# A change to a kernel

A Trainium2 kernel in raw Bass. Each change is traced through the code before it is run; then its result is given, and at the end why.

## The inputs

From the reference program:

~~~python
kernel_name = 'mk_flamingo_gated_d1_seqx_r8_6c934b'
~~~

The reference program's inputs, by name, type and shape:

~~~text
x: float32 [16, 128, 256]
ctx_2048: float32 [16, 128, 256]
mask_Bx1x2048_fk1: float32 [16, 1, 256]
g_xattn: float32 [1]
g_ffn: float32 [1]
L0_xattn_Wq: float32 [128, 128]
L0_xattn_bq: float32 [128]
L0_xattn_Wk: float32 [128, 128]
L0_xattn_bk: float32 [128]
L0_xattn_Wv: float32 [128, 128]
L0_xattn_bv: float32 [128]
L0_ffn_W_gate: float32 [16, 256]
L0_ffn_W_qkv: float32 [768, 256]
~~~

## The kernel

This version passes the check below. Parts that the changes do not touch are left out, as marked.

~~~python
import struct
from contextlib import ExitStack
import concourse.bass as bass
from concourse import mybir
F32 = mybir.dt.float32
BF16 = mybir.dt.bfloat16
ALU = mybir.AluOpType
ACT = mybir.ActivationFunctionType
AX = mybir.AxisListType
P = 128
LEVELS = 3
MAX_LEVELS = 2
# ... lines 13 to 15 left out
PAIRS = [(0, 0), (1, 0), (2, 0), (0, 1), (1, 1), (0, 2)]
Q_RUNS = [(0, 0, 3), (3, 0, 2), (5, 0, 1)]
K_RUNS = [(0, 0, 3), (3, 1, 2), (5, 2, 1)]
MAX_ROW = 96
ROWS = MAX_ROW + MAX_LEVELS
HALF = 64
RING = 4
LAG = 11
V_RING = 6
DMA = 16
class Batch:
    def __init__(self, c):
        self.c = c
    def __add__(self, n):
        return Batch(self.c + n)
    def times(self, f, extra=0):
        return f * self.c + extra
    def uses(self, f, extra=0, ring=2):
        return f * (self.c // ring) + extra
    @property
    def index(self):
        return self.c
    def slot(self, ring=2):
        return self.c % ring
def reached(eng, semaphore, b, per_batch, extra=0):
    if b.times(per_batch, extra) > 0:
        eng.wait_ge(semaphore, b.times(per_batch, extra))
class Chain:
    def __init__(self, eng, sem):
        self.eng, self.sem, self.n = eng, sem, 0
# ... lines 46 to 49 left out
    def passed(self, mark):
        self.eng.wait_ge(self.sem, mark)
    def __call__(self, instruction):
        self.passed(self.mark(instruction))
def flamingo_kernel(nc, x, ctx_in, mask, g_xattn, g_ffn, Wq, bq, Wk, bk, Wv, bv, W_gate, W_qkv, out):
    B, T, C = x.shape
    H = W_gate.shape[0]
    DX = T // H
# ... lines 58 to 60 left out
    HP = H // 2
    NP = len(PAIRS)
    ROWS_X = DX * DX
    MAX_X = ROWS_X - MAX_LEVELS
    AUG, FREE = NP, NP + 1
    assert T == P and C == PT * P and ROWS_X == HALF and NP * DF == MAX_ROW
    assert NP + MAX_LEVELS == DX and HP == DX and P == 2 * DX * HP
    assert P // GROUPS >= 2 * DX + 2 and H == GROUPS * GROUPS
    XATTN_SCALE = float(DX) ** -0.5
    FFN_SCALE = float(DF) ** -0.5
    aug_pairs = nc.dram_tensor("aug_pairs", (B, 2, 2, DX, C), BF16).ap()
    qf_levels = nc.dram_tensor("qf_levels", (B, LEVELS, DF, H, T), BF16).ap()
    with ExitStack() as stack:
# ... lines 74 to 83 left out
        def bank_outputs(b):
            return BANK_PV if b.c == B - 1 else BANK_D
        def bank_back(b):
            return BANK_B if b.c == B - 1 else BANK_D
# ... lines 88 to 95 left out
        wqkv_rows = sb("wqkv_rows", [P, 3 * C // P, C])
        wgate_rows = sb("wgate_rows", [H, C])
# ... lines 98 to 104 left out
        mask_rows = sb("mask_rows", [B * PT, P])
        mask_col = sb("mask_col", [P, B * PT])
        mask_gate = sb("mask_gate", [P, B * PT])
        mask_b = sb("mask_b", [B, C])
        aug_f = sb("aug_f", [B, 2, C])
        aug_r = sb("aug_r", [B, 2, C])
        aug_levels = sb("aug_levels", [B, 2, LEVELS, C], BF16)
        wfT = sb("wfT", [P, PT, 3 * C + H])
        xs = sb("xs", [P, B, C])
        ctx = sb("ctx", [P, RING, C])
        mask_all = sb("mask_all", [P, RING, C])
        stats = sb("stats", [P, RING, 6])
        meanvar = sb("meanvar", [P, RING, 2])
        rstd = sb("rstd", [P, RING, 1])
        xn = sb("xn", [P, C])
        qk_raw = sb("qk_raw", [P, 2, C])
        qk_f = sb("qk_f", [P, 2, C])
        qk_rest = sb("qk_rest", [P, 2, C])
        qk_levels = sb("qk_levels", [P, 2, 2, LEVELS, C], BF16)
        v_sum = sb("v_sum", [P, PT, P])
        v_cols = sb("v_cols", [P, V_RING, PT, H, 32])
        stacks = sb("stacks", [P, RING, 2, HP, C], BF16)
        qf_stack = sb("qf_stack", [ROWS, RING, H, T], BF16)
        aug_last = sb("aug_last", [B, 2, MAX_LEVELS, C], BF16)
        zero_col = sb("zero_col", [P, 1])
        neg_max = sb("neg_max", [P, 2, 2, HP * PT])
        max_levels = sb("max_levels", [P, 2, MAX_LEVELS, HP * PT], BF16)
        max_rows = sb("max_rows", [MAX_LEVELS * H * PT, P], BF16)
        probs = sb("probs", [P, 2, GROUPS, PT * C])
        pv_out = sb("pv_out", [P, 2 * C])
        recip = sb("recip", [P, 32])
        recip_g = sb("recip_g", [P, 32])
        attn_t = sb("attn_t", [P, PT, P])
        stats_f = sb("stats_f", [P, 6])
        meanvar_f = sb("meanvar_f", [P, 2])
        rstd_f = sb("rstd_f", [P, 1])
        xn_f = sb("xn_f", [P, C])
        xnT = sb("xnT", [P, PT, T])
        qf_f = sb("qf_f", [P, PT * T])
        qf_rest = sb("qf_rest", [P, PT * T])
        qf_lev = sb("qf_lev", [P, LEVELS, PT * T], BF16)
        neg_logit = sb("neg_logit", [P, H])
        top_neg = sb("top_neg", [P, 1])
        gate_e = sb("gate_e", [P, H])
        gate_sum = sb("gate_sum", [P, 2])
        rank = sb("rank", [P, H])
        rank_top = sb("rank_top", [P, 1])
        kv_sel = sb("kv_sel", [P, 2, DF, H])
        kv_one = sb("kv_one", [P, 2, DF])
        kf_rest = sb("kf_rest", [P, 2, DF])
        kf_rows = sb("kf_rows", [P, ROWS], BF16)
        vf_cols = sb("vf_cols", [P, RING, P // GROUPS])
        kf_stack = sb("kf_stack", [ROWS, RING, T], BF16)
        neg_max_f = sb("neg_max_f", [P, H])
        maxf_levels = sb("maxf_levels", [P, MAX_LEVELS * H], BF16)
        maxf_rows = sb("maxf_rows", [MAX_LEVELS * H, P], BF16)
        probs_f = sb("probs_f", [P, 2, H * T])
        pvf_out = sb("pvf_out", [P, BANK])
        recip_f = sb("recip_f", [P, H])
        y_f = sb("y_f", [P, C])
        S = {}
        for name in (
            "weights_in bias_in gates_in bv_in maskrow_in mask_in qkv_in "
            "const_ready pool_chain dve_chain last_ready stack_clear stack_clear_v causal_ready w_transposed w_copied "
            "wf_transposed wf_copied "
            "bias_ordered bias_mm bias_copied tanh_done aug_ready maskT_mm maskcol_ready aug_written vcols_zero vcols_clear zero_ready vcols_ready "
            "norm_stats rstd_ready xn_ready qk_mm v_mm qk_copied v_added qk_masked qk_high qk_resid qk_mid qk_low v_ready "
            "scores_max max_taken max_split maxT_mm maxT_copied scores_exp exp_done pv_done pv_copied "
            "outT_mm attn_normed attnT_mm x_updated "
            "f_stats f_rstd f_xn f_xnT_mm f_xnT f_kg_mm f_v_mm f_q_mm f_logit_in f_logit f_gate_e f_k_selected f_v_selected f_q_copied f_q_high f_q_resid f_q_mid "
            "f_q_low f_kT_in f_kT_mm f_kT f_scores_max f_max_taken f_max_split f_maxT_mm f_maxT_copied f_scores_exp "
            "f_exp_done f_masked f_pv_done f_pv_copied f_outT_mm f_y_ready f_out_ready"
        ).split():
            S[name] = sem(name)
        in_loaded = [sem(f"in_loaded{i}") for i in range(RING)]
        x_loaded = [sem(f"x_loaded{i}") for i in range(2 * RING)]
        stack_in = [sem(f"stack_in{i}") for i in range(RING)]
        max_in = [sem(f"max_in{i}") for i in range(2)]
        f_levels_out = [sem(f"f_levels_out{i}") for i in range(2)]
        f_stack_in = [sem(f"f_stack_in{i}") for i in range(2)]
        f_max_in = [sem(f"f_max_in{i}") for i in range(2)]
        out_written = sem("out_written")
        MAX_COLS = MAX_LEVELS * HP * PT
        AUG_DMAS = 2 * LEVELS + 1
        PAIR_DMAS = 2 * NP
        def aug_dmas(b):
            return 4 if b.c < 2 else 2
        def stack_due(b):
            return sum(PAIR_DMAS + aug_dmas(Batch(c)) for c in range(b.slot(RING), b.c + 1, RING)) * DMA
        TWO_ONES = struct.unpack("<f", struct.pack("<HH", 0x3F80, 0x3F80))[0]
        def clear_stack(eng, n, signal):
            for side, value in enumerate((0.0, TWO_ONES)):
                eng.memset(stacks[:, n, side].rearrange("p h c -> p (h c)").bitcast(F32), value).then_inc(signal, 1)
        def schedule(cross_step, causal_step):
            for s in range(-3, B + 2):
                cross_step(Batch(s))
            for s in range(1, B + 1):
                causal_step(Batch(s))
        def entering(s):
            return [s + 3] if live(s + 3) else []
        JOIN = B + 1
        def place(s, h):
            return s.c - JOIN, h
        def moments_due(s):
            if s.c == -3:
                return [Batch(1), Batch(2)]
            return [s + 5] if live(s + 5) else []
# ... lines 212 to 217 stand in the diff
            return 0 <= b.c < B
        def lagged(s, n, lag, per_batch):
            return (s + -1, n - lag + per_batch) if n < lag else (s, n - lag)
        def fill_pairs(eng, b, side, level):
            for n in range(NP):
                if PAIRS[n][side] == level:
                    eng.dma_start(stacks[n:P:DX, b.slot(RING), side], qk_levels[:, b.slot(), side, level, :])\
                        .then_inc(stack_in[b.slot(RING)], DMA)
        def fill_aug(eng, b):
            for side in range(2):
                if aug_dmas(b) == 2:
                    eng.dma_start(stacks[AUG:P:DX, b.slot(RING), side],
                                  aug_pairs[b.index][side].rearrange("r d c -> (r d) c").unsqueeze(1)
                                  .to_broadcast([2 * DX, HP, C])).then_inc(stack_in[b.slot(RING)], DMA)
                else:
                    for par in range(2):
                        eng.dma_start(stacks[par * HALF + AUG:(par + 1) * HALF:DX, b.slot(RING), side],
                                      aug_pairs[b.index][side, 0].unsqueeze(1).to_broadcast([DX, HP, C]))\
                            .then_inc(stack_in[b.slot(RING)], DMA)
        def stack_cleared(eng, b):
            if b.c in (0, 3):
# ... lines 239 to 244 stand in the diff
            def load_x(b):
                sp.dma_start(xs[:, b, :], x[b]).then_inc(x_loaded[b % (2 * RING)], DMA)
            load_x(0)
            sp.dma_start(ctx[:, 0, :], ctx_in[0]).then_inc(in_loaded[0], DMA)
            sp.dma_start(mask_all[:, 0, :], mask[0].to_broadcast([P, C])).then_inc(in_loaded[0], DMA)
            sp.dma_start(mask_b[:, :], mask.rearrange("b a c -> (b a) c")).then_inc(S["mask_in"], DMA)
            sp.dma_start(mask_rows[:, :], mask.rearrange("b a (t p) -> (b a t) p", p=P)).then_inc(S["maskrow_in"], DMA)
            sp.dma_start(bv_all[:, :], bv.rearrange("(a n) -> a n", a=1).to_broadcast([P, P])).then_inc(S["bv_in"], DMA)
            load_x(1)
            sp.dma_start(ctx[:, 1, :], ctx_in[1]).then_inc(in_loaded[1], DMA)
            sp.dma_start(mask_all[:, 1, :], mask[1].to_broadcast([P, C])).then_inc(in_loaded[1], DMA)
            load_x(2)
            for n, v in enumerate((g_xattn, g_ffn)):
                sp.dma_start(gates_in[:, n:n + 1], v.rearrange("(a n) -> a n", a=1).to_broadcast([P, 1]))\
                    .then_inc(S["gates_in"], DMA)
            load_x(3)
            sp.dma_start(ctx[:, 2, :], ctx_in[2]).then_inc(in_loaded[2], DMA)
# ... lines 262 to 276 stand in the diff
                reached(sp, S["v_mm"], b, 1, 1 - RING)
                reached(sp, S["qk_masked"], b, 1, 1 - RING)
                sp.dma_start(ctx[:, b.slot(RING), :], ctx_in[b.index]).then_inc(in_loaded[b.slot(RING)], DMA)
                sp.dma_start(mask_all[:, b.slot(RING), :], mask[b.index].to_broadcast([P, C]))\
                    .then_inc(in_loaded[b.slot(RING)], DMA)
                if b.c == 3:
                    load_x(4)
                if b.c + 2 < B:
                    load_x(b.c + 2)
# ... lines 286 to 292 stand in the diff
                sp.wait_ge(S["qk_high"], b.times(2, 2))
                for side in own:
                    fill_pairs(sp, b, side, 0)
                if b.c == 0:
                    sp.wait_ge(S["aug_written"], AUG_DMAS * DMA)
                if b.c == 2:
                    sp.wait_ge(S["aug_written"], 2 * AUG_DMAS * DMA)
                fill_aug(sp, b)
                sp.wait_ge(S["qk_mid"], b.times(2, 2))
                for side in own:
                    fill_pairs(sp, b, side, 1)
# ... lines 304 to 333 stand in the diff
                if not live(b):
                    return
                sp.wait_ge(S["f_q_low"], b.times(1, 1))
                for t in range(PT):
                    n = DF // PT
                    sp.dma_start(qf_levels[b.index][:, t * n:(t + 1) * n].rearrange("l d h c -> (d h) l c"),
                                 qf_lev[:, :, t * T:(t + 1) * T]).then_inc(f_levels_out[b.slot()], DMA)
            def load_f_stack(b):
                if not live(b):
                    return
                sp.wait_ge(f_levels_out[b.slot()], b.uses(PT * DMA, PT * DMA))
                for pair, level, n in Q_RUNS:
                    sp.dma_start(qf_stack[pair * DF:(pair + n) * DF, b.slot(RING), :, :],
                                 qf_levels[b.index][level:level + n].rearrange("l d h c -> (l d) h c"))\
                        .then_inc(f_stack_in[b.slot()], DMA)
            def load_f_max(b):
                if not live(b):
                    return
                sp.wait_ge(S["f_maxT_copied"], b.times(1, 1))
                sp.dma_start(qf_stack[MAX_ROW:ROWS, b.slot(RING), :, :], maxf_rows[:, :])\
                    .then_inc(f_max_in[b.slot()], DMA)
            def store(b):
                if not live(b):
                    return
                sp.wait_ge(S["f_out_ready"], b.times(1, 1))
                sp.dma_start(out[b.index], xs[:, b.index, :]).then_inc(out_written, DMA)
            def causal_step(s):
                load_f_stack(s + 2)
                load_f_max(s + 1)
                write_f_levels(s + 3)
                store(s + -1)
            schedule(cross_step, causal_step)
            for i in range(2):
                sp.wait_ge(f_levels_out[i], B // 2 * PT * DMA)
            sp.wait_ge(S["aug_written"], 2 * AUG_DMAS * DMA)
            sp.wait_ge(out_written, B * DMA)
        @block.gpsimd
        def _(pool):
            chain = Chain(pool, S["pool_chain"])
            chain(nc.gpsimd.memset(ident[:, :], 0.0))
            chain(nc.gpsimd.affine_select(out=ident[:, :], in_=ident[:, :], compare_op=ALU.not_equal, fill=1.0, base=0,
                                          pattern=[[-1, P]], channel_multiplier=1))
            nc.gpsimd.tensor_copy(ident_bf[:, :], ident[:, :]).then_inc(S["const_ready"], 1)
            nc.gpsimd.memset(ones_row[:, :], 1.0).then_inc(S["const_ready"], 1)
            chain(nc.gpsimd.memset(half_power[:, :], -0.5))
            nc.gpsimd.memset(zero_col[:, :], 0.0).then_inc(S["zero_ready"], 1)
            chain(nc.gpsimd.memset(aug_last[:, :, :, :], 0.0))
            nc.gpsimd.memset(aug_last[:, 1, 1, :], 1.0).then_inc(S["last_ready"], 2)
            clear_stack(nc.gpsimd, 1, S["stack_clear"])
            def inverse_std(r, mv, ready, signal, b):
                pool.wait_ge(ready, b.times(1, 1))
                chain(nc.gpsimd.tensor_scalar(r, mv[:, 1:2], EPS, None, ALU.add))
                nc.gpsimd.tensor_tensor(r, r, half_power[:, :], ALU.pow).then_inc(signal, 1)
            def place_values(b):
                pool.wait_ge(S["v_added"], b.times(1, 1))
                if b.c == 0:
                    pool.wait_ge(S["maskcol_ready"], 1)
                if b.c < V_RING:
                    if b.c < 2:
                        pool.wait_ge(S["vcols_zero"], b.c + 1)
                    else:
                        pool.wait_ge(S["vcols_clear"], b.c - 1)
                    for slot in range(2):
                        view = v_cols[:, b.c, :, :, :].rearrange("p t (r s j) x -> p (t r) s j x", s=2, j=GROUPS)
                        nc.gpsimd.memset(view[:, :, slot, :, 2 * DX + slot:2 * DX + slot + 1], 1.0)\
                            .then_inc(S["vcols_ready"], 1)
                    pool.wait_ge(S["vcols_ready"], 2 * b.c + 2)
                reached(pool, S["pv_done"], b, 4, 4 - 4 * V_RING)
                for t in range(PT):
                    for slot in range(2):
                        dst = v_cols[:, b.slot(V_RING), t, :, :].rearrange("p (r s j) x -> p r s j x", s=2, j=GROUPS)
                        src = v_sum[:, t, :].rearrange("p (r s j d) -> p r s j d", s=2, j=GROUPS, d=DX)
                        col = mask_col[:, bass.ds(b.times(PT, t), 1)]
                        last = nc.gpsimd.tensor_tensor(
                            dst[:, :, slot, :, slot * DX:(slot + 1) * DX], src[:, :, slot, :, :],
                            col.unsqueeze(2).unsqueeze(3).to_broadcast([P, 2, GROUPS, DX]), ALU.mult)
                last.then_inc(S["v_ready"], 1)
            def fill_causal():
                chain(nc.gpsimd.memset(causal_bf[:, :], 0.0))
                chain(nc.gpsimd.affine_select(out=causal_bf[:, :], in_=causal_bf[:, :], compare_op=ALU.is_ge, fill=-1e30,
                                              base=0, pattern=[[-1, P]], channel_multiplier=1))
                chain(nc.gpsimd.memset(vf_cols[:, :, :], 0.0))
                chain(nc.gpsimd.memset(vf_cols[:, :, DF:DF + 1], 1.0))
                for h in range(H):
                    nc.gpsimd.memset(first_head[:, h:h + 1], float(H - h))
                nc.gpsimd.memset(kf_rows[:, :], 1.0).then_inc(S["causal_ready"], 1)
            def cross_step(s):
                if s.c == -3:
                    inverse_std(rstd[:, 0, :], meanvar[:, 0, :], S["norm_stats"], S["rstd_ready"], Batch(0))
                    clear_stack(nc.gpsimd, 2, S["stack_clear"])
                if s.c == -1:
                    fill_causal()
                for new in entering(s):
                    levels = qk_levels[:, new.slot()]
                    pool.wait_ge(S["qk_copied"], new.times(2, 2))
                    pool.wait_ge(in_loaded[new.slot(RING)], new.uses(2 * DMA, 2 * DMA, RING))
                    nc.gpsimd.tensor_tensor(qk_f[:, :, :], qk_raw[:, :, :],
                                            mask_all[:, new.slot(RING), :].unsqueeze(1).to_broadcast([P, 2, C]),
# ... lines 432 to 434 left out
                    pool.wait_ge(S["qk_high"], new.times(2, 2))
# ... lines 436 to 441 left out
                    pool.wait_ge(S["qk_mid"], new.times(2, 2))
                    nc.gpsimd.tensor_tensor(levels[:, :, 2, :], qk_rest[:, :, :], levels[:, :, 1, :], ALU.subtract)\
                        .then_inc(S["qk_low"], 1)
# ... lines 445 to 478 left out
        def _(pe):
# ... lines 480 to 485 left out
            pe.wait_ge(S["bias_ordered"], 2)
            for n in range(2):
                last = mm(psum[:, BANK_B, n:n + 1], bias_perm[0:1, n, :], ones_row[0:1, 0:1], start=True, stop=True)
            last.then_inc(S["bias_mm"], 1)
            pe.wait_ge(S["w_copied"], 3)
            def turn_mask():
                pe.wait_ge(S["maskrow_in"], DMA)
                nc.tensor.transpose(psum[:, bank_max[0], 0:B * PT], mask_rows[:, :], ident[0:B * PT, 0:B * PT])\
                    .then_inc(S["maskT_mm"], 1)
            def project_k(b, turned):
                if live(turned):
                    pe.wait_ge(S["maxT_copied"], turned.times(1, 1))
# ... lines 498 to 501 left out
            def project_q(b, turned):
                pe.wait_ge(S["xn_ready"], b.times(1, 1))
                if turned:
                    pe.wait_ge(S["maxT_copied"], turned.times(1, 1))
# ... lines 506 to 520 left out
            def max_scores(b, h, t):
                first = h % 2 * HALF
                last = mm(psum[:, bank_max[b.times(H, h) % len(bank_max)], t * C:(t + 1) * C],
                          stacks[first:first + MAX_X, b.slot(RING), 0, h // 2, t * P:(t + 1) * P],
                          stacks[first:first + MAX_X, b.slot(RING), 1, h // 2, :], start=True, stop=True)
                if t == PT - 1:
                    last.then_inc(S["scores_max"], 1)
            def turn_max(b):
                pe.wait_ge(S["max_split"], b.times(1, 1))
                pe.wait_ge(S["v_added"], min(b.c + 3, B))
                if K_AHEAD <= b.c + 3 < B:
                    pe.wait_ge(S["qk_copied"], 2 * (b.c + 3) + 1)
                if b.c == B - 1:
                    pe.wait_ge(S["f_q_copied"], 1)
                nc.tensor.transpose(psum[0:MAX_LEVELS * H * PT, BANK_C, 0:P // 2].bitcast(BF16),
                                    max_levels[:, :, :, :].rearrange("p r l x -> p (r l x)"),
                                    ident_bf[:, :]).then_inc(S["maxT_mm"], 1)
            def exp_free(b, h):
                if h == 0:
                    pe.wait_ge(max_in[b.slot()], b.uses(2 * DMA, 2 * DMA))
                reached(pe, S["exp_done"], b, H, h - 1)
            def exp_scores(b, h, t):
                first = h % 2 * HALF
                last = mm(psum[:, bank_exp[h % 2], t * C:(t + 1) * C],
                          stacks[first:first + ROWS_X, b.slot(RING), 1, h // 2, t * P:(t + 1) * P],
                          stacks[first:first + ROWS_X, b.slot(RING), 0, h // 2, :], start=True, stop=True)
# ... lines 547 to 572 left out
            def turn_back(b):
                pe.wait_ge(S["attn_normed"], b.times(1, 1))
                if b.c == B - 1:
# ... lines 576 to 579 left out
            def turn_ffn_weights(s, part):
                if part == 0:
                    pe.wait_ge(S["qkv_in"], 2 * DMA)
                pe.wait_ge(S["x_updated"], s.c - 1)
                if part < 3:
                    for c in range(PT):
                        for t in range(PT):
                            last = nc.tensor.transpose(psum[:, BANK_D, c * C + t * P:c * C + (t + 1) * P],
                                                       wqkv_rows[:, part * PT + t, c * P:(c + 1) * P], ident[:, :])
                else:
                    for c in range(PT):
                        last = nc.tensor.transpose(psum[:, BANK_D, c * H:(c + 1) * H],
                                                   wgate_rows[:, c * P:(c + 1) * P], ident[0:H, 0:H])
                last.then_inc(S["wf_transposed"], 1)
            def cross_step(s):
                out_b, nxt = s + -2, s + 1
                if s.c == -1:
                    pe.wait_ge(S["maskcol_ready"], 1)
                for h in range(H):
# ... lines 599 to 619 left out
                    for new in entering(s):
# ... lines 621 to 626 left out
                    if h == H - 1 and K_AHEAD <= s.c + 4 < B:
# ... lines 628 to 630 left out
                    if h == 1 and live(out_b) and out_b.c < B - 1:
# ... lines 632 to 642 left out
                    if at == (-2, 2):
                        pe.wait_ge(S["max_taken"], H * B)
# ... lines 645 to 674 left out
            def f_turn_x(b):
                pe.wait_ge(S["f_xn"], b.times(1, 1))
                if b.c == 0:
                    pe.wait_ge(S["maxT_copied"], B - 1)
# ... lines 679 to 694 left out
            def f_project_q(b):
                pe.wait_ge(S["f_xnT"], b.times(1, 1))
                reached(pe, S["f_v_selected"], b, 1)
                if b.c < 2:
                    pe.wait_ge(S["maxT_copied"], B - 1 + b.c)
# ... lines 700 to 710 left out
            def f_max_scores(b, n):
                if n == 0:
                    pe.wait_ge(S["f_kT"], b.times(1, 1))
                    pe.wait_ge(f_stack_in[b.slot()], b.uses(len(Q_RUNS) * DMA, len(Q_RUNS) * DMA))
                if n == (0 if b.c < 1 else 1):
                    reached(pe, S["f_maxT_copied"], b, 1)
                    if b.c == 1:
                        pe.wait_ge(S["x_updated"], B - 1)
                reached(pe, S["f_max_taken"], b, 4, n if b.c < 1 else n - 1)
                bank = bank_max_f(b, n)
                mm(psum[:, bank, :].rearrange("p (h t) -> p h t", h=GROUPS), ident_bf[:, :],
                   causal_bf[:, :].unsqueeze(1).to_broadcast([P, GROUPS, T]), start=True, stop=False,
# ... lines 723 to 729 left out
            def f_turn_max(b):
                pe.wait_ge(S["f_max_split"], b.times(1, 1))
                nc.tensor.transpose(psum[0:MAX_LEVELS * H, bank_max_f(b, 1), 0:P // 2].bitcast(BF16), maxf_levels[:, :],
# ... lines 733 to 740 left out
            def f_value_product(b):
                pe.wait_ge(S["f_masked"], b.times(4, 4))
                if b.c == 0:
                    pe.wait_ge(S["attn_normed"], B)
# ... lines 745 to 754 left out
            def f_units(s):
                before, nxt, new = s + -1, s + 1, s + 3
                for n in range(4):
# ... lines 758 to 761 left out
                    if n == 0 and s.c == 0:
                        turn_outputs(Batch(B - 1))
# ... lines 764 to 788 left out
        def _(act):
            def copy(dst, src, bias=0.0, scale=1.0, function=ACT.Copy):
                return nc.scalar.activation(dst, src, function, bias=bias, scale=scale)
            for n, w in enumerate((Wq, Wk, Wv)):
                act.dma_start(w_rows[:, n, :], w).then_inc(S["weights_in"], DMA)
            for n, v in enumerate((bq, bk)):
                act.dma_start(bias_rows[:, n, :], v.rearrange("(a n) -> a n", a=1)).then_inc(S["bias_in"], DMA)
            act.wait_ge(S["bias_in"], 2 * DMA)
            for n, scale in enumerate((XATTN_SCALE, 1.0)):
                copy(bias_perm[:, n, :].rearrange("a (r d h) -> a r d h", r=2, h=HP),
                     bias_rows[:, n, :].rearrange("a (h r d) -> a r d h", r=2, d=DX), scale=scale).then_inc(S["bias_ordered"], 1)
            act.wait_ge(S["bias_mm"], 1)
            for n in range(2):
                copy(bias_col[:, n:n + 1], psum[:, BANK_B, n:n + 1]).then_inc(S["bias_copied"], 1)
            def cross_step(s):
                before = s + -1
                def copy_max(b):
                    act.wait_ge(S["maxT_mm"], b.times(1, 1))
                    if b.c >= 1:
                        last = b + -1
                        act.wait_ge(max_in[last.slot()], last.uses(2 * DMA, 2 * DMA))
                    copy(max_rows[:, :], psum[0:MAX_LEVELS * H * PT, BANK_C, 0:P // 2].bitcast(BF16))\
                        .then_inc(S["maxT_copied"], 1)
                def copy_ffn_weights(part):
                    act.wait_ge(S["wf_transposed"], part + 1)
                    if part == 0:
                        for c in range(PT):
                            copy(wfT[:, c, 0:C].rearrange("p (d h) -> p h d", h=H),
                                 psum[:, BANK_D, c * C:(c + 1) * C].rearrange("p (h d) -> p h d", h=H),
                                 scale=FFN_SCALE).then_inc(S["wf_copied"], 1)
                    elif part < 3:
                        first = K_COL if part == 1 else V_COL
                        for c in range(PT):
                            copy(wfT[:, c, first:first + C].rearrange("p (d h) -> p h d", h=H),
                                 psum[:, BANK_D, c * C:(c + 1) * C].rearrange("p (h d) -> p h d", h=H))\
                                .then_inc(S["wf_copied"], 1)
                    else:
                        copy(wfT[:, :, G_COL:G_COL + H], psum[:, BANK_D, 0:PT * H].rearrange("p (c h) -> p c h", c=PT))\
                            .then_inc(S["wf_copied"], 1)
                def copy_projection(b, n):
                    if b.c == 0 and n == 1:
                        act.wait_ge(S["bias_copied"], 2)
                    act.wait_ge(S["qk_mm"], b.times(2, 2 if b.c < K_AHEAD else 2 - n))
                    if n == 1:
                        reached(act, S["qk_masked"], b, 1)
                    copy(qk_raw[:, n, :], psum[:, BANK_C, n * C:(n + 1) * C], bias=bias_col[:, n:n + 1],
                         function=ACT.Identity).then_inc(S["qk_copied"], 1)
                for h in range(H):
                    b, e = lagged(s, h, LAG, H)
                    quad, j = divmod(e, GROUPS)
                    if h == 15 and live(before):
                        act.wait_ge(S["pv_done"], before.times(4, 4))
                        copy(pv_out[:, :], psum[:, BANK_PV, :]).then_inc(S["pv_copied"], 1)
                    if live(b):
                        act.wait_ge(S["scores_exp"], b.times(H, e + 1))
                        if j == 0:
                            reached(act, S["pv_done"], b, 4, quad - 1)
                        nc.scalar.activation(probs[:, quad % 2, j, :], psum[:, bank_exp[e % 2], :], ACT.Exp)\
# ... lines 847 to 852 stand in the diff
                        if h == 5:
                            if new.c < K_AHEAD:
                                copy_projection(new, 1)
                            copy_projection(new, 0)
                        n = h - 9
                        if n in (0, 1):
                            if n == 0:
                                if new.c >= 2:
                                    last = new + -2
                                    act.wait_ge(stack_in[last.slot(RING)], stack_due(last))
                                act.wait_ge(S["qk_masked"], new.times(1, 1))
                            copy(qk_levels[:, new.slot(), n, 0, :], qk_f[:, n, :]).then_inc(S["qk_high"], 1)
                        n = h - 12
                        if n in (0, 1):
                            if n == 0:
                                act.wait_ge(S["qk_resid"], new.times(1, 1))
# ... lines 869 to 890 stand in the diff
                    if h == 15 and s.c == -2:
                        act.wait_ge(S["gates_in"], 2 * DMA)
                        nc.scalar.activation(gates[:, :], gates_in[:, :], ACT.Tanh).then_inc(S["tanh_done"], 1)
                    at = place(s, h)
                    if at == (-3, 7):
                        f_copy_x(Batch(0))
                    if at == (-3, 10):
                        f_copy_q(Batch(0))
                        f_high_q(Batch(0))
                    if at == (-3, 13):
                        f_mid_q(Batch(0))
                    if at == (-2, 2):
                        f_copy_logit(Batch(0))
                    if at == (-2, 5):
                        f_copy_x(Batch(1))
                    if at == (-2, 6):
                        f_weigh_heads(Batch(0))
                    if at == (-2, 8):
                        f_copy_q(Batch(1))
                        f_high_q(Batch(1))
                    if at == (-2, 12):
                        f_copy_k(Batch(0))
                        f_mid_q(Batch(1))
                    if at == (-2, 14):
                        f_copy_logit(Batch(1))
                    if at == (-1, 2):
                        f_weigh_heads(Batch(1))
                    if at == (-1, 7):
                        f_copy_x(Batch(2))
                    if at == (-1, 10):
                        f_copy_q(Batch(2))
                        f_copy_max(Batch(0))
                        f_high_q(Batch(2))
                    if at == (-1, 13):
                        f_copy_logit(Batch(2))
                        f_copy_k(Batch(1))
                    if at == (-1, 15):
                        f_mid_q(Batch(2))
                    if at == (0, 2):
                        causal_step(Batch(0))
            def f_weigh_heads(b):
                act.wait_ge(S["f_logit"], b.times(1, 1))
                nc.scalar.activation(gate_e[:, :], neg_logit[:, :], ACT.Exp, bias=top_neg[:, 0:1], scale=-1.0,
                                     accum_out=gate_sum[:, 0:1]).then_inc(S["f_gate_e"], 1)
            def f_copy_x(b):
                act.wait_ge(S["f_xnT_mm"], b.times(1, 1))
                copy(xnT[:, :, :], psum[:, BANK_C if b.c == 0 else BANK_B, 0:PT * T].rearrange("p (c t) -> p c t", c=PT))\
                    .then_inc(S["f_xnT"], 1)
            def f_copy_q(b):
                act.wait_ge(S["f_q_mm"], b.times(1, 1))
                reached(act, S["f_q_low"], b, 1)
                copy(qf_f[:, :], psum[:, BANK_C, 0:PT * T]).then_inc(S["f_q_copied"], 1)
            def f_copy_logit(b):
                act.wait_ge(S["f_kg_mm"], b.times(1, 1))
                copy(neg_logit[:, :], psum[:, BANK_A, C:C + H], scale=-1.0).then_inc(S["f_logit_in"], 1)
            def f_high_q(b):
# ... lines 947 to 954 left out
            def f_copy_max(b):
# ... lines 956 to 959 left out
                copy(maxf_rows[:, :], psum[0:MAX_LEVELS * H, bank_max_f(b, 1), 0:P // 2].bitcast(BF16))\
# ... lines 961 to 994 left out
        def _(dve):
            chain = Chain(dve, S["dve_chain"])
            v = nc.vector
            clear_stack(v, 0, S["stack_clear_v"])
# ... lines 999 to 1006 left out
            def split_mask():
# ... lines 1008 to 1010 left out
                chain(v.tensor_copy(aug_levels[:, :, 0, :], aug_f[:, :, :]))
                chain(v.tensor_tensor(aug_r[:, :, :], aug_f[:, :, :], aug_levels[:, :, 0, :], ALU.subtract))
                chain(v.tensor_copy(aug_levels[:, :, 1, :], aug_r[:, :, :]))
                v.tensor_tensor(aug_levels[:, :, 2, :], aug_r[:, :, :], aug_levels[:, :, 1, :], ALU.subtract)\
                    .then_inc(S["aug_ready"], 1)
# ... lines 1016 to 1028 left out
            def normalise_outputs(part, b, mark=None):
                rows = psum[:, bank_outputs(b), :].rearrange("p (g j x) -> p g j x", g=2 * PT, j=GROUPS)
                if part == 0:
                    dve.wait_ge(S["outT_mm"], b.times(1, 1))
                    return chain.mark(v.reciprocal(recip[:, :].rearrange("p (g j s) -> p g j s", g=2 * PT, j=GROUPS),
                                                   rows[:, :, :, 2 * DX:2 * DX + 2]))
                chain.passed(mark)
                if part == 1:
                    return chain.mark(v.tensor_tensor(
                        recip_g[:, :].rearrange("p (t n) -> p t n", t=PT), recip[:, :].rearrange("p (t n) -> p t n", t=PT),
                        mask_gate[:, bass.ds(b.times(PT), PT)].unsqueeze(2).to_broadcast([P, PT, 2 * 8]), ALU.mult))
                dst = attn_t[:, :, :].rearrange("p t (r s j d) -> p (t r) s j d", r=2, s=2, j=GROUPS)
                scale = recip_g[:, :].rearrange("p (g j s) -> p g j s", g=2 * PT, j=GROUPS)
                for slot in range(2):
                    last = v.tensor_tensor(dst[:, :, slot, :, :], rows[:, :, :, slot * DX:(slot + 1) * DX],
                                           scale[:, :, :, slot].unsqueeze(3).to_broadcast([P, 2 * PT, GROUPS, DX]),
                                           ALU.mult)
                last.then_inc(S["attn_normed"], 1)
            def cross_step(s):
                out_b, nxt = s + -2, s + 1
                split = stat = norm = None
                def split_part(part, mark):
                    return split_max(part, neg_max[:, s.slot()], [max_levels[:, :, l, :] for l in range(MAX_LEVELS)],
# ... lines 1052 to 1065 left out
                for h in range(H):
# ... lines 1067 to 1107 left out
                    for new in entering(s):
# ... lines 1109 to 1112 left out
                        if h == 11:
# ... lines 1114 to 1117 left out
                            v.tensor_tensor(v_sum[:, :, :],
                                            psum[:, BANK_C, 0:PT * P].rearrange("p (t o) -> p t o", t=PT),
                                            bv_all[:, :].unsqueeze(1).to_broadcast([P, PT, P]), ALU.add)\
# ... lines 1121 to 1125 left out
                    if h == 4 and s.c == -3:
                        v.memset(v_cols[:, 0], 0.0).then_inc(S["vcols_zero"], 1)
                    if h == 5 and s.c == -2:
                        v.memset(v_cols[:, 1], 0.0).then_inc(S["vcols_zero"], 1)
                        clear_stack(v, 3, S["stack_clear_v"])
                    if h == 4 and s.c == -1:
                        dve.wait_ge(S["maskcol_ready"], 1)
                        dve.wait_ge(S["tanh_done"], 1)
# ... lines 1134 to 1143 left out
            def lay_out_k(part, mark):
# ... lines 1145 to 1147 left out
                if part == 0:
                    return chain.mark(v.tensor_copy(k_rows[:, 0:3, :], kk.to_broadcast([P, 3, DF])))
                if part == 1:
                    return chain.mark(v.tensor_tensor(kf_rest[:, :, :], kk.to_broadcast([P, 2, DF]), k_rows[:, 0:2, :],
# ... lines 1152 to 1155 left out
            def finish(part, b, mark=None):
# ... lines 1157 to 1162 left out
                v.tensor_tensor(y_f[:, :].rearrange("p (g j d) -> p j g d", g=GROUPS, j=GROUPS), rows[:, :, :, 0:DF],
                                recip_f[:, :].rearrange("p (j g) -> p j g", j=GROUPS).unsqueeze(3)
                                .to_broadcast([P, GROUPS, GROUPS, DF]), ALU.mult).then_inc(S["f_y_ready"], 1)
            class Causal:
# ... lines 1167 to 1177 left out
                def split_part(self, part, mark=None):
                    if live(self.nxt):
                        return split_max(part, neg_max_f[:, :],
                                         [maxf_levels[:, l * H:(l + 1) * H] for l in range(MAX_LEVELS)],
# ... lines 1182 to 1212 left out
                def choose(self, n, columns, signal):
                    chain.passed(self.head)
                    v.scalar_tensor_tensor(kv_sel[:, n], rank[:, :].unsqueeze(1).to_broadcast([P, DF, H]),
                                           rank_top[:, 0:1], columns.rearrange("p (d h) -> p d h", h=H),
                                           ALU.is_ge, ALU.mult).then_inc(signal, 1)
                def choose_value(self):
                    nxt2 = self.nxt2
                    if live(nxt2):
                        dve.wait_ge(S["f_v_mm"], nxt2.times(1, 1))
                        if nxt2.c == 0:
                            dve.wait_ge(S["maxT_copied"], B)
# ... lines 1224 to 1300 left out
~~~

## The check

Each version is built for the chip and then run in the instruction-level simulator with its race detector on. The run must end, and the outputs must be finite and agree with the reference within bounds. A version can fail by a data race, a semaphore race, a deadlock, NaN or inf, wrong values, a read of memory that it has not written, or a refusal by the build. The simulator fills memory that was never written with NaN and refuses most reads of bytes that still belong to an earlier tile.

## Change 1, to the kernel above

~~~diff
--- before.py
+++ after.py
@@ -212,6 +212,8 @@
         K_AHEAD = 6
         K_COL, G_COL, V_COL = C, 2 * C, 2 * C + H
         FFN_WEIGHTS = 4
+        FROM_SP = 3
+        K_FROM_ACT = 3
         def ffn_weights_due(s):
             return s.c - FFN_WEIGHTS if 0 <= s.c - FFN_WEIGHTS < 4 else None
         def live(b):
@@ -239,6 +241,22 @@
                 eng.wait_ge(S["stack_clear_v"], 2 if b.c == 0 else 4)
             else:
                 eng.wait_ge(S["stack_clear"], 2 * b.c)
+        def load_max(eng, b):
+            if not live(b):
+                return
+            eng.wait_ge(S["maxT_copied"], b.times(1, 1))
+            for par in range(2):
+                first = par * HALF + MAX_X
+                eng.dma_start(stacks[first:first + MAX_LEVELS, b.slot(RING), 0],
+                              max_rows[par * MAX_COLS:(par + 1) * MAX_COLS, :])\
+                    .then_inc(max_in[b.slot()], DMA)
+        def write_aug(eng, par):
+            for pair, level, n in Q_RUNS:
+                eng.dma_start(aug_pairs[:, 0, par, pair:pair + n], aug_levels[:, 0, level:level + n])\
+                    .then_inc(S["aug_written"], DMA)
+            for pair, level, n in K_RUNS:
+                eng.dma_start(aug_pairs[:, 1, par, pair:pair + n],
+                              aug_levels[:, 1, level:level + 1].to_broadcast([B, n, C])).then_inc(S["aug_written"], DMA)
         block = stack.enter_context(nc.Block())
         @block.sync
         def _(sp):
@@ -262,15 +280,8 @@
             sp.dma_start(mask_all[:, 2, :], mask[2].to_broadcast([P, C])).then_inc(in_loaded[2], DMA)
             sp.wait_ge(S["last_ready"], 2)
             sp.dma_start(aug_pairs[:, :, 0, NP:DX], aug_last[:, :, :, :]).then_inc(S["aug_written"], DMA)
-            def write_aug(par):
-                for pair, level, n in Q_RUNS:
-                    sp.dma_start(aug_pairs[:, 0, par, pair:pair + n], aug_levels[:, 0, level:level + n])\
-                        .then_inc(S["aug_written"], DMA)
-                for pair, level, n in K_RUNS:
-                    sp.dma_start(aug_pairs[:, 1, par, pair:pair + n],
-                                 aug_levels[:, 1, level:level + 1].to_broadcast([B, n, C])).then_inc(S["aug_written"], DMA)
             sp.wait_ge(S["aug_ready"], 1)
-            write_aug(0)
+            write_aug(sp, 0)
             def load_inputs(b):
                 if not live(b):
                     return
@@ -286,7 +297,7 @@
             def fill_stack(b):
                 if not live(b):
                     return
-                own = range(1 if b.c == 0 else 2)
+                own = range(1 if b.c < K_FROM_ACT else 2)
                 reached(sp, S["scores_exp"], b, H, H - RING * H)
                 if b.slot(RING) == b.c:
                     stack_cleared(sp, b)
@@ -304,30 +315,16 @@
                 sp.wait_ge(S["qk_low"], b.times(1, 1))
                 for side in own:
                     fill_pairs(sp, b, side, 2)
-            def load_max(b):
-                if not live(b):
-                    return
-                sp.wait_ge(S["maxT_copied"], b.times(1, 1))
-                for par in range(2):
-                    first = par * HALF + MAX_X
-                    sp.dma_start(stacks[first:first + MAX_LEVELS, b.slot(RING), 0],
-                                 max_rows[par * MAX_COLS:(par + 1) * MAX_COLS, :])\
-                        .then_inc(max_in[b.slot()], DMA)
             def cross_step(s):
                 if s.c >= 0:
-                    load_max(s)
+                    if s.c >= FROM_SP:
+                        load_max(sp, s)
                 if s.c == -3:
                     fill_stack(s + 3)
                     load_inputs(s + 6)
                 else:
                     load_inputs(s + 6)
-                    if s.c == -2:
-                        sp.dma_start(aug_pairs[:, :, 1, NP:DX], aug_last[:, :, :, :]).then_inc(S["aug_written"], DMA)
-                        write_aug(1)
                     fill_stack(s + 3)
-                if s.c == 2:
-                    sp.dma_start(wqkv_rows[:, :, :], W_qkv.rearrange("(n p) c -> p n c", p=P)).then_inc(S["qkv_in"], DMA)
-                    sp.dma_start(wgate_rows[:, :], W_gate).then_inc(S["qkv_in"], DMA)
                 if s.c - JOIN >= -3:
                     causal_step(Batch(s.c - JOIN))
             def write_f_levels(b):
@@ -847,6 +844,8 @@
                             .then_inc(S["exp_done"], 1)
                     if h == 3 and live(s):
                         copy_max(s)
+                        if s.c < FROM_SP:
+                            load_max(act, s)
                     if h == 13 and ffn_weights_due(s) is not None:
                         copy_ffn_weights(ffn_weights_due(s))
                     for new in entering(s):
@@ -869,22 +868,36 @@
                             copy(qk_levels[:, new.slot(), n, 1, :], qk_rest[:, n, :]).then_inc(S["qk_mid"], 1)
                     if h == 0 and K_AHEAD <= s.c + 3 < B:
                         copy_projection(s + 3, 1)
-                    if h == 10 and s.c == -3:
-                        act.wait_ge(S["qk_high"], 2)
-                        act.wait_ge(S["stack_clear_v"], 2)
-                        fill_pairs(act, Batch(0), 1, 0)
-                    if h == 13 and s.c == -3:
-                        act.wait_ge(S["qk_mid"], 2)
-                        fill_pairs(act, Batch(0), 1, 1)
-                    if h == 7 and s.c == -2:
-                        act.wait_ge(S["qk_low"], 1)
-                        fill_pairs(act, Batch(0), 1, 2)
+                    for new in entering(s):
+                        if new.c < K_FROM_ACT:
+                            if h == 10:
+                                act.wait_ge(S["qk_high"], new.times(2, 2))
+                                if new.c == 0:
+                                    act.wait_ge(S["stack_clear_v"], 2)
+                                else:
+                                    act.wait_ge(S["stack_clear"], 2 * new.c)
+                                fill_pairs(act, new, 1, 0)
+                            if h == 13:
+                                act.wait_ge(S["qk_mid"], new.times(2, 2))
+                                fill_pairs(act, new, 1, 1)
+                    if h == 7 and 0 <= s.c + 2 < K_FROM_ACT:
+                        act.wait_ge(S["qk_low"], s.times(1, 3))
+                        fill_pairs(act, s + 2, 1, 2)
                     if h in (1, 2, 6, 7) and s.c == -1:
                         if h == 1:
                             act.wait_ge(S["zero_ready"], 1)
                         n = [1, 2, 6, 7].index(h) + 2
                         copy(v_cols[:, n].rearrange("p t h x -> p (t h x)"), zero_col[:, :].to_broadcast([P, PT * H * 32]))\
                             .then_inc(S["vcols_clear"], 1)
+                        if h == 2:
+                            act.wait_ge(S["last_ready"], 2)
+                            act.wait_ge(S["aug_ready"], 1)
+                            act.dma_start(aug_pairs[:, :, 1, NP:DX], aug_last[:, :, :, :]).then_inc(S["aug_written"], DMA)
+                            write_aug(act, 1)
+                        if h == 7:
+                            act.dma_start(wqkv_rows[:, :, :], W_qkv.rearrange("(n p) c -> p n c", p=P))\
+                                .then_inc(S["qkv_in"], DMA)
+                            act.dma_start(wgate_rows[:, :], W_gate).then_inc(S["qkv_in"], DMA)
                     if h == 7 and s.c == -3:
                         act.wait_ge(S["maskT_mm"], 1)
                         copy(mask_col[:, :], psum[:, bank_max[0], 0:B * PT]).then_inc(S["maskcol_ready"], 1)
~~~

### Trace

1. The hunks, in order.
- Constants `FROM_SP = 3` and `K_FROM_ACT = 3`.
- `load_max` and `write_aug` become shared helpers that take an engine. They touch `stacks` rows 62:64 and 126:128, `max_rows`, `max_in`, `aug_pairs`, `aug_levels` and `aug_written`.
- SP: the local `write_aug` goes and `write_aug(sp, 0)` is called.
- `fill_stack`: `own` is side 0 alone for batches 0 to 2.
- SP `cross_step`: `load_max` runs only for s >= 3. The `par` 1 augmentation writes and the loads of `wqkv_rows` and `wgate_rows` leave SP.
- ACT: `load_max(act, s)` for s < 3 after `copy_max(s)`.
- ACT: key-side fills for batches 0 to 2; `aug_pairs` par 1 at s = -1, h = 2; FFN weight loads at s = -1, h = 7.

2. Names and operand legality. `load_max` uses `MAX_COLS`, `MAX_X`, `HALF`, `max_in` and `live`, all bound before the blocks run. Its operands keep their shapes: 32 rows of `max_rows` by 128 into 2 partitions. The Trainium skill (DMA page) lists plain DMAs from ACT as HWDGE, like SP's, with no cast or transpose here. The operands are legal.

3. Key-side fills: are all twelve pair DMAs of each batch issued once? For batches 0, 1 and 2, SP issues side 0, six DMAs over the three levels. ACT issues side 1, levels 0 and 1, at h = 10 and 13 of s = -3, -2, -1, and level 2 at h = 7 of s = -2, -1, 0. The last guard is `0 <= s.c + 2 < K_FROM_ACT`, and its batch is `s + 2`, so 0, 1, 2. The wait `s.times(1, 3)` gives 1, 2, 3, equal to batch + 1. From batch 3, `own` is `range(2)`. `stack_due` counts 12 + 4 or 12 + 2, which still matches.

4. Clears before those fills. Batch 0 waits `stack_clear_v` >= 2. Batches 1 and 2 wait `stack_clear` >= 2 and >= 4, and Pool signals two memsets for slot 1 and two for slot 2, in that order. These are the thresholds of `stack_cleared`. Slots 0 to 2 are first uses, so no `scores_exp` wait is needed. This closes.

5. Can ACT wait on its own later DMA? At h = 9 with `new.c >= 2`, it waits `stack_in` for batch `new - 2`. For new = 2 (s = -1) the batch 0 level 2 fill went out at s = -2, h = 7. For new = 3 (s = 0), batch 1's went out at s = -1, h = 7. For new = 4 (s = 1), batch 2's went out at s = 0, h = 7. SP's share of batch 2 needs `aug_written` >= 224, whose last seven DMAs ACT issues at s = -1, h = 2, ahead of the s = 1 wait. No cycle appears.

6. `load_max` split over two queues. `max_in[0]` takes batch 0 (ACT), 2 (ACT), 4 (SP); `max_in[1]` takes 1 (ACT), 3 (SP). Could batch 3's increments meet the wait for batch 1, at 32? SP issues batch 3 after `maxT_copied` >= 4. ACT's `copy_max(2)` waits `max_in[1]` >= 32 before that. Batch 1's two DMAs have therefore landed before batch 3's are issued. The same wait in `copy_max(1)` separates batches 0 and 2. `max_rows` reuse is covered by that wait too. The rows 62:64 written are outside `max_scores`' `first + MAX_X` range. This closes.

7. FFN weights. `qkv_in` receives two DMAs, both from ACT now, and `turn_ffn_weights` waits `2 * DMA`. Only two increments exist, so no mixture is possible. `wqkv_rows` and `wgate_rows` have these DMAs as their printed writers. SP's removed waits: `load_max` at s = 0 to 2 no longer holds SP, but `load_inputs` keeps `v_mm` and `qk_masked`, and `fill_stack` keeps `scores_exp` and the `qk_*` waits.

8. `aug_written`. SP issues one `aug_last` DMA plus `write_aug(sp, 0)`, 3 + 3, so 7 x 16 = 112 from SP. ACT issues another 7, 112 more. SP waits in `fill_stack`: `if b.c == 0: sp.wait_ge(S["aug_written"], AUG_DMAS * DMA)`, which is 112, and 224 at batch 2 and at the end. Before the change both groups came from SP, and the second was issued at s = -2, after SP had passed the 112 wait in `fill_stack(0)` at s = -3. Program order on one sequencer kept the second group from helping that wait.

Now the question is whether anything orders ACT's seven after SP's 112 wait, or after the landing of the first seven.

9. ACT's waits up to its s = -1, h = 2:
- Startup: `bias_in`, `bias_mm`.
- s = -3 and -2: `qk_mm`, `bias_copied`, `qk_masked`, `qk_resid`, `qk_high`, `qk_mid`, `stack_clear_v`, `stack_clear`, `maskT_mm`, `qk_low` >= 1, `gates_in`.
- s = -1: `zero_ready` at h = 1; then `last_ready` and `aug_ready`.

`last_ready` and `aug_ready` are the very signals that release SP's first group; they say nothing of its completion. `gates_in` comes from DMAs issued before SP waits for `last_ready`.

Does `qk_masked` >= 2 lead back to SP after its wait? It needs `in_loaded[1]`, issued at startup, and batch 1's projection of x 1, also loaded at startup. `moments_due` at s = -3 and -2 covers batches 1, 2 and 3, whose x are startup loads. x 4 is the first load issued after `fill_stack(0)`, and its moments fall at s = -1.

The ACT wait that would give the order is `stack_in[0]` at `stack_due(Batch(0))`, because SP's `fill_aug` DMAs come after the 112 wait. For new = 2 it stands at h = 9 of s = -1, seven steps after the writes at h = 2. The order is therefore absent on ACT's printed path. Parts of Pool, PE and DVE are left out, and an edge could only come through them; batch 0's first scores belong to s = -1 by `nxt = s + 1`, which is too late for these signals.

10. Consequence. With k of SP's DMAs still in flight, ACT's increments can raise `aug_written` to 112. SP would then run `fill_aug(0)` and read `aug_pairs[0][side, 0]` rows that may not be written. The Trainium skill (DMA page) warns of exactly this arithmetic when DMAs in flight share a semaphore, and states that nothing orders DMAs across engines. On likely timing the first seven land long before ACT arrives, so values would be right; the fault is that the threshold can be met by different increments. Per-engine pairs such as `stack_clear` and `stack_clear_v` keep producers apart elsewhere.

11. Data side of the same move. ACT writes par 1 rows and SP writes par 0 rows of `aug_pairs`, which are disjoint. Batches 0 and 1 read only `[side, 0]`; batch 2 reads both after 224, which needs all fourteen DMAs. `aug_last` and `aug_levels` are ready by the two waits at h = 2. No further fault lies here.

12. Weighing. Fills, maximum rows and weights all close. The one open place is SP's 112 wait on `aug_written`, now shared by two unordered queues. It is likely to be reported as a semaphore race before any wrong value shows. The residual chance of a pass rests on an ordering edge through the left-out Pool, PE or DVE lines.

Verdict before the run: it fails with a semaphore race (chance of passing: 27 in 100).

### Result

The version failed with a semaphore race.

~~~text
SemaphoreRace: Activation (I-4950) increments semaphore 125:aug_written from 112 to 128 and is not ordered after SP (I-82)'s wait for it >= 112, which can be met by SP (I-68) (incremented it to 16), SP (I-70) (incremented it to 32), SP (I-71) (incremented it to 48), SP (I-72) (incremented it to 64), SP (I-73) (incremented it to 80), SP (I-74) (incremented it to 96), SP (I-75) (incremented it to 112) and also by SP (I-70) (incremented it to 32), SP (I-71) (incremented it to 48), SP (I-72) (incremented it to 64), SP (I-73) (incremented it to 80), SP (I-74) (incremented it to 96), SP (I-75) (incremented it to 112) and this update: on hardware the wait may pass after either.
~~~

## Trying a fix

Steps 8 to 10 found it: the Activation increment from 112 to 128 belongs to ACT's moved group, and SP's wait for 112 counts SP's own seven. ACT must issue after those seven land, so it needs its own 112 wait, which keeps the moved writes on ACT.

~~~diff
--- before.py
+++ after.py
@@ -893,4 +893,5 @@
                             act.wait_ge(S["last_ready"], 2)
                             act.wait_ge(S["aug_ready"], 1)
+                            act.wait_ge(S["aug_written"], AUG_DMAS * DMA)
                             act.dma_start(aug_pairs[:, :, 1, NP:DX], aug_last[:, :, :, :]).then_inc(S["aug_written"], DMA)
                             write_aug(act, 1)
~~~

Only SP's seven DMAs can bring aug_written to 112 before ACT passes, so ACT's increments follow every one that SP's wait counted. No cycle arises: SP issues those seven after last_ready and aug_ready, ahead of fill_stack(0). The waits for 224 count all fourteen. max_in, qkv_in and stack_in keep their order on the printed lines. The remaining risk is a second fault, likely in left-out lines, that this report hid. Chance of passing: 88 in 100.

The patched version passed the check.

The pass confirms that ACT's 112 wait orders its seven DMAs after SP's. It shows nothing about a chip, where the patched version was not run. The patch cures the fault and keeps the moved writes on ACT, but ACT now stands at h = 2 of s = -1 until SP's seven land. "so it needs its own 112 wait" is too strong: a semaphore apart for ACT's group would also do, with SP's waits for 224 changed to wait for both groups.

## Why change 1 failed

A wait for at least a count is safe from an increment that could stand in for a counted one only if that increment is ordered after the wait, or after the increments that the wait counted. That is the rule of the race report, and the Trainium skill (DMA page) agrees: DMAs in flight that share a semaphore can pass a wait before one has landed. Before the change, program order on SP put the second group behind the wait in `fill_stack(0)`. A chip is exposed, though ACT's late issue makes a stale read of `aug_pairs` improbable.

The trace in hindsight. Steps 8 to 10 decided it, and they hold but for one clause of step 9, named below. Step 9 left room for a hidden edge through left-out Pool, PE or DVE lines; the message settles that doubt, since no such edge orders the pair.

One clause of step 9 is too wide: "x 4 is the first load issued after `fill_stack(0)`" holds only among the x loads, since `load_inputs` for batch 3 issues `ctx` and `mask_all` slot 3 before `load_x(4)`. The argument does not depend on it.

The trace named no second fault, and the pass of the patched version shows none in the moved fills, maximum rows or weight loads.

To carry over. When part of a group of DMAs moves to another issuing engine but keeps its semaphore, check whether every earlier, lower threshold on that semaphore is still passed, or its counted DMAs have landed, before the moved DMAs are issued; program order on the old queue may have been the only guard.
